# A change to a kernel

A Trainium2 kernel in Tile for eight cores. Each change is traced through the code before it is run; then its result is given, and at the end why.

## The inputs

From the reference program:

~~~python
kernel_name = 'mk_xattn_seq_d2_seqx_r4_4d7997'
~~~

The reference program's inputs, by name, type and shape, before any split over the cores:

~~~text
x: bfloat16 [64, 128, 256]
ctx_1024: bfloat16 [64, 128, 256]
L0_xattn_ln_q_g: bfloat16 [256]
L0_xattn_ln_q_b: bfloat16 [256]
L0_xattn_ln_k_g: bfloat16 [256]
L0_xattn_ln_k_b: bfloat16 [256]
L0_xattn_ln_v_g: bfloat16 [256]
L0_xattn_ln_v_b: bfloat16 [256]
L0_xattn_Wq: bfloat16 [16, 64, 256]
L0_xattn_Wk: bfloat16 [16, 64, 256]
L0_xattn_Wv: bfloat16 [16, 64, 256]
L0_xattn_fc_w: bfloat16 [256, 1024]
L0_xattn_fc_b: bfloat16 [256]
L0_xattn_rel_bias: bfloat16 [1023]
L0_xattn_ln2_g: bfloat16 [256]
L0_xattn_ln2_b: bfloat16 [256]
L0_xattn_W1: bfloat16 [1024, 256]
L0_xattn_b1: bfloat16 [1024]
L0_xattn_W2: bfloat16 [256, 1024]
L0_xattn_b2: bfloat16 [256]
L1_xattn_Wq: bfloat16 [256, 256]
L1_xattn_bq: bfloat16 [256]
L1_xattn_Wk: bfloat16 [256, 16]
L1_xattn_bk: bfloat16 [16]
L1_xattn_Wv: bfloat16 [256, 16]
L1_xattn_bv: bfloat16 [16]
L1_xattn_Wo: bfloat16 [256, 256]
L1_xattn_bo: bfloat16 [256]
L1_xattn_Wg: bfloat16 [512, 256]
L1_xattn_bg: bfloat16 [256]
L1_xattn_rms_w: bfloat16 [256]
~~~

## The kernel

This version passes the check below. Parts that the changes do not touch are left out, as marked.

~~~python
import concourse.bass as bass
from concourse import mybir
from concourse.masks import make_identity
from contextlib import ExitStack
BF = mybir.dt.bfloat16
F32 = mybir.dt.float32
AF = mybir.ActivationFunctionType
OP = mybir.AluOpType
AX = mybir.AxisListType
NB = 8
D = 256
SHIFT0 = 30.0
SHIFT1 = 30.0
RL_LO = 2.0 ** -100
RL_HI = 2.0 ** 70
PREFIX0 = "L0_xattn_"
PREFIX1 = "L1_xattn_"
X_LAST = 7
F_PRIO = (9.5, 11.0)
L1_PRIO = 12.0
L1_STEP = 0.5
Y_FIRST = 0
LAT = 0.18
EVAC_V = 0.3
SAME = 0.10
TABLE_LOAD = 1.28
def input_shard_spec():
    cores = ("core_a", "core_b", "hbm")
    return {"x": (cores, None, None), "ctx_1024": (cores, None, None)}
def dram_ap(t, offset, ap):
    return bass.AP(t, offset, ap)
def bcast_mid(ap, n):
    return ap.unsqueeze(1).to_broadcast([ap.shape[0], n, ap.shape[1]])
def bcast_last(ap, n):
    return ap.unsqueeze(2).to_broadcast([ap.shape[0], ap.shape[1], n])
PRIOS = (
    -1643, 301, -481, -225, -77, -4, -471, -682, -331, -306, 318, 36, 110, 104, -604, 59, -37, 11, -521, -385, -452,
    -74, 295, -38, -1054, -148, -1091, -51, 452, 203, -558, -538, -581, -255, -598, -431, -164, -1112, -829, -175,
    -350, -502, -586, -540, -718, -578, -709, -358, 199, -193, -340, 360, -438, 35, 1042, 35, 1389, -131, 1090, -19,
    740, -307, 821, -477, 1123, -102, 1216, -232, 1224, -51, 1318, 86, 1434, 24, 1415, -6, 1336, 114, 1025, -486,
    1292, -49, 1406, 115, 1487, 81, 761, 74, 743, 82, 548, 88, 762, -211, 582, -199, 569, -77, 440, -96, 747, -437,
    -677, -301, -394, -665, -562, -1200, -546, -554, -528, -658, -703, -340, -418, -245, -327, -43, 279, -416, -67,
    338, 2, -51, 1418, -69, 1319, -55, 1437, -39, 1454, -230, 1411, -74, 1246, -44, 1072, -85, 1139, -21, 1316, -22,
    1358, -30, 1364, -50, 1277, -46, 1338, -54, 1334, -28, 1378, -11, 1275, -65, 626, -60, 948, -77, 950, -66, 825,
    -90, 912, -118, 940, -147, 597, -158, 783, 493, -353, 194, -965, -67, -922, 100, -539, 261, -37, 57, -1212, -15,
    -902, 50, -817, 47, -1251, -775, 36, -106, -264, -216, -406, -522, -472, -462, -449, -810, -526, -402, -687,
    -462, 109, -315, -179, -547, -857, -45, -575, 279, -453, -274, 695, 33, -121, -201, 51, -111, -319, -64, 153,
    -475, -3, 228, -663, 130, 103, -471, -109, -495, -731, -239, -764, 402, -99, 300, 796, -29, 121, -485, 28, 150,
    -341, 0, -218, -518, -70, -82, -683, -188, -266, -684, -500, -651, -997, -269, -1350, 361, -649, -335, 618, 38,
    -82, -319, -16, -86, -468, -59, -277, -469, -54, -114, -478, -55, -94, -501, -267, -453, -987, -117, -1302, 473,
    -886, -623, 564, 88, -104, -37, 30, -432, 16, 44, 89, -395, -76, 30, -356, 70, 64, -335, -115, -364, -856, -136,
    -699, 198, -106, -803, 828, 128, -380, 240, 70, 202, 205, 41, 135, -293, 52, 89, -265, 89, -44, -464, -373,
    -472, -727, -72, -1053, 68, -834, -795, 623, -113, -72, -324, 76, -30, -146, 62, -14, -322, 20, -58, -769, 15,
    -74, -532, -468, -788, -721, 163, -647, 273, -828, -337, 688, 129, 425, 408, 371, 468, 134, 127, -77, -135,
    -188, -241, -225, 444, 350, -48, 15, -630, -454, 206, -146, 52, -252, -224, 978, -543, -434, 68, -14, 100, -498,
    -371, -43, 474, -18, 752, -205, 206, -253, 397, 578, 360, 849, 598, 771, 129, 937, 176, 71, 107, 228, -19, 280,
    -32, 631, -193, -1001, -257, -1219, -585, -991, -976, -1306, -712, -1008, -1555, -1824, -1229, -171, -377, -448,
    -874, -946, -238, -270, -142, 650, 688, 508, 242, 665, 164, 443, 365, 984, 468, 668, 421, 719, 186, 716, 252,
    -11, 418, -69, 511, -576, 414, -281, -77, -1287, -1114, -1087, -993, 507, -346, 515, 1029, -219, -724, 118,
    -350, -343, -716, 248, -336, -517, -359, -149, 108, -555, -115, -551, -887, -801, -1074, 80, 328, 37, -21, 151,
    1035, 64, 728, -123, -697, 116, 29, 350, 396, 531, 195, 50, 281, 575, 293, -26, 295, -86, -325, -238, -544, 249,
    399, -248, -292, 126, 1177, 250, 672, -84, -741, -95, -296, -107, 170, 458, -555, -356, -91, 289, 143, -364,
    -92, -500, -817, -579, -1099, 78, -310, -561, -1005, 307, 1008, 612, 893, -50, -603, -367, -352, -514, -170,
    -42, -778, -813, -629, -279, -268, -705, -214, -662, -1033, -842, -1517, -2, -124, -569, -295, 73, 938, 172,
    879, 167, -635, -183, 561, -282, -360, 622, -236, -24, 265, 284, 620, 103, 642, 31, -681, -882, -1200, -157,
    254, -97, -416, 111, 623, 235, 979, 211, -751, -252, -9, 431, 132, 973, 160, 229, 230, 182, 739, -48, 986, -67,
    -333, -417, -87, 462, 240, -354, -181, 584, 765, 355, 1206, 586, -547, 99, 122, 282, 263, 669, 510, 439, 654,
    1012, 1046, 394, 1214, 150, 75, 74, 252, 729, 649, -93, -200, 248, 1171, 814, 1296, 357, -462, 334, 168, 233,
    -20, 356, 270, 382, 425, 901, 649, -157, 659, 280, -171, -153, -408, 971, 1074, 540, 487, 316, 1654, 718, 1044,
    1034, 401, 347, 459, -23, 291, -127, 37, 1133, -1511)
PENS = (
    102, 149, 121, 10, 3, 7, -81, -112, -73, 15, -260, -166, -18, -140, -238, -89, 144, -421, 104, -1, 292, 295,
    197, 139, 210, 57, -11, 428, 158, -7, 90, 262, 125, 36, -13, -13, -13, 268, 212, -7, -111, -120, -3, 166, 34,
    162, -38, 61, 39, 142, 36, 170, 142, 8, -65, -24, -65, -94, -99, -184, 23, -61, -48, -98, -60, -89, -95, -124,
    -103, -71, -27, -71, -125, -58, 52, 9, -39, 38, 41, -61, -33, -52, 8, -41, -46, -80, -30, 51, 94, 95, 115, 53,
    128, -18, 95, 56, 164, 100, 139, 115, 139, 272, 286, 84, 59, 58, 110, 210, 326, 81, 33, 68, 14, 208, 257, 242,
    158, 121, 145, 305, 119, 157, 339, 66, 124, 67, 47, 95, 75, 4, 50, 2, 25, -123, -61, -155, -81, -115, -100,
    -198, -180, -246, -232, -261, -210, -214, -79, -204, -175, -166, -137, -163, -119, -148, -148, -116, -161, -207,
    -166, -195, -108, -208, -106, -97, 8, -66, -131, -235, -135, -88, 37, -252, -157, -463, -148, -217, -93, -27,
    -54, 84, -53, -455, 27, -395, -18, -46, 40, 21, 24, 109, 124, -15, -162, -213, -103, -204, -188, -262, -378,
    -281, -237, -283, -150, -178, -250, -81, -195, -140, -218, -190, -212, -54, -52, -7, -46, 83, -76, -156, 1,
    -112, -53, -123, -246, -23, -119, -178, 26, 84, 29, 113, 94, 119, 16, 47, -87, 169, 142, 65, 98, 213, 17, -121,
    72, -128, -52, 11, 54, 214, 154, 106, 253, 215, 130, 244, 220, 176, 158, 251, 134, 216, 285, 330, 289, 265, 232,
    197, 397, 260, 234, 235, 224, 267, 185, 99, 177, 122, 10, 103, 154, 306, 60, 65, -72, 107, -32, 16, -19, 89, 5,
    6, 178, -4, 81, 49, -2, 72, 49, 5, 117, 62, -6, -11, 160, 31, -82, -170, -86, -69, -14, -26, -2, 86, -80, -35,
    75, -105, -78, -153, -161, -56, -6, -154, -6, 39, -31, 5, 77, 108, -77, -151, -79, -113, -11, -95, -90, -4,
    -102, -119, -4, -90, -141, -45, -38, -13, -108, -113, -30, -79, -156, -50, -118, 39, -134, -127, -9, -54, 50,
    -75, 131, 234, 73, 102, 185, 92, -35, 2, -81, -22, -48, 9, 189, 282, 71, 91, 75, 163, 53, 123, 76, 22, 74, -3,
    132, 301, 67, -175, -111, -201, -192, 387, 8, -307, -140, -344, -91, -267, -14, -309, 116, -199, 40, -247, 40,
    -161, -17, -153, -68, -119, -4, -155, -41, -243, -63, -274, -180, -203, -274, -124, -255, -167, -204, -118,
    -264, -149, -343, -69, -187, -26, -204, -88, -14, -257, -37, -76, 40, -145, -37, -253, 40, -135, -12, -23, 114,
    -72, 195, 49, 246, -34, 258, -57, 34, 225, 149, 103, 81, 159, 42, 70, -122, 175, -146, 94, -4, 129, -137, 27,
    -44, -113, -37, -41, -80, -74, -44, -227, 40, -77, 16, 136, -120, -103, 104, 93, 23, 128, 175, 163, 51, -15,
    376, 515, 72, -31, -241, 137, 146, 95, 136, 140, 244, -16, 243, 32, 42, 55, -192, -42, 111, -91, -46, 113, 168,
    122, -71, -130, 106, 311, -183, -201, -370, -70, -32, -65, -51, -116, 21, -200, 60, -87, 13, 77, -199, 45, 17,
    -68, -55, 81, 171, 59, 6, -46, 160, 426, 94, 180, -121, 185, 148, -18, 23, -26, 52, -283, 22, -122, -33, 28,
    -27, -20, 125, -102, -16, 90, 88, -12, -67, -264, 71, 317, -84, -72, -340, -29, 73, 2, 25, -16, 85, -345, -91,
    -102, 6, 51, -118, -60, 32, -179, -116, 127, -59, 54, -117, -107, -62, 216, -160, -284, -429, -115, -76, -109,
    -68, -42, -144, -501, -211, -135, 41, 163, -56, -20, 52, 5, 75, 239, 186, 113, -30, 27, 95, 355, 1, -142, -302,
    3, 97, 168, 220, 148, 102, -59, 190, 90, 221, 343, 116, 154, 246, 140, 73, 186, 99, 129, 22, 55, 273, 431, 84,
    -33, -181, 4, 193, 234, 264, 296, 250, -31, 188, 138, 189, 117, -109, -80, 91, 86, 40, 212, 103, 42, -163, -129,
    66, 173, -77, -367, -553, -117, -152, -137, -67, -175, 126, -355, -280, -579)
class Buf:
    def __init__(self, pool, shape, dtype, name, tag=None, bufs=1):
        self.args = (pool, shape, dtype, name, tag or name, bufs)
        self.tag, self.bufs = (id(pool), tag or name), bufs
        self.users, self.t = [], None
    def alloc(self):
        pool, shape, dtype, name, tag, bufs = self.args
        self.t = pool.tile(shape, dtype, name=name, tag=tag, bufs=bufs)
    def __getitem__(self, ix):
        return self.t[ix]
class Op:
    __slots__ = ("alts", "prio", "phase", "deps", "nsucc", "bufs", "eng", "end", "order", "table", "slack", "succ", "left", "gate", "idle", "rt")
class Plan:
    def __init__(self):
        self.ops, self.writers, self.phase = [], {}, 0
    def have(self, token, at):
        o = Op()
        o.alts, o.prio, o.phase, o.deps, o.bufs = [], 0, 0, [], []
        o.eng, o.end, o.order, o.table, o.slack = "DMA", at, -1, None, 0
        self.writers.setdefault(token, []).append(o)
    def add(self, alts, r=(), w=(), prio=0.0, table=None, slack=0.0, phase=None, gate=None):
        o = Op()
        o.gate = gate
        o.alts, o.prio, o.table, o.phase, o.slack = alts, prio, table, phase, slack
        o.deps = []
        for t in r:
            assert t in self.writers, t
            o.deps += [d for d in self.writers[t] if d not in o.deps]
        for t in w:
            self.writers.setdefault(t, []).append(o)
        o.bufs = []
        for t in list(r) + list(w):
            b = t[0] if isinstance(t, tuple) else t
            if isinstance(b, Buf) and b not in o.bufs:
                o.bufs.append(b)
                b.users.append(o)
        o.eng = o.end = o.order = None
        self.ops.append(o)
        return o
    def tune(self, prios, pens):
        for o, p, q in zip(self.ops, prios, pens):
            o.prio += p / 100
            o.alts = o.alts[:1] + [(*a[:3], (a[3] if len(a) > 3 else 0.0) + q / 100) for a in o.alts[1:]]
    def schedule(self):
        free, table = {}, [None]
        live = {}
        for o in self.ops:
            o.succ, o.left = [], 0
        for o in self.ops:
            for d in o.deps:
                if d.order is None:
                    d.succ.append(o)
                    o.left += 1
        ready = []
        def make_ready(o):
            o.rt = {}
            for alt in o.alts:
                eng = alt[0]
                o.rt[eng] = max([d.end + (SAME if d.eng == eng else LAT) for d in o.deps], default=0.0)
            ready.append(o)
        for o in self.ops:
            if o.left == 0:
                make_ready(o)
        phased = [o for o in self.ops if o.phase is not None]
        n, order = 0, []
        allocated = set()
        while n < len(self.ops):
            phased = [o for o in phased if o.order is None]
            cur = min((o.phase for o in phased), default=None)
            waiting = min((o.phase for o in phased if o.left), default=99)
            cands = []
            for o in ready:
                if o.gate is not None and o.gate > waiting:
                    continue
                if o.phase is not None and o.phase != cur:
                    continue
                at, ok, new = 0.0, True, {}
                for b in o.bufs:
                    if id(b) in allocated:
                        continue
                    lst = live.get(b.tag, ())
                    ahead = new.get(b.tag, 0)
                    new[b.tag] = ahead + 1
                    if len(lst) + ahead >= b.bufs:
                        for u in lst[ahead - b.bufs].users:
                            if u.order is None:
                                ok = False
                                break
                            at = max(at, u.end + LAT)
                    if not ok:
                        break
                if not ok:
                    continue
                best = None
                for alt in o.alts:
                    eng, cost = alt[0], alt[1]
                    st = max(at, o.rt[eng], free.get(eng, 0.0))
                    c = cost
                    if eng == "S" and o.table is not None and table[0] is not None and o.table != table[0]:
                        c = cost + TABLE_LOAD
                    key = st + c + (alt[3] if len(alt) > 3 else 0.0)
                    if best is None or key < best[0]:
                        best = (key, st, st + c, eng, alt)
                cands.append((best[1], o.prio, best, o, at))
            assert cands, "no instruction can be issued"
            lo = min(c[0] for c in cands)
            pick = min((c for c in cands if c[0] <= lo + 0.02), key=lambda c: (c[1], c[0]))
            eng = pick[2][3]
            for c in cands:
                if c[2][3] == eng and c[1] < pick[1] - 0.25 and c[0] < pick[0] + 0.15:
                    pick = c
            st, _, best, o, _ = pick
            for b in o.bufs:
# ... lines 216 to 232 left out
    def emit(self, warm):
        for o, alt in self.order:
            for b in o.bufs:
                if b.t is None:
                    b.alloc()
            if o.idle >= 0.25 and o.bufs and o.bufs[-1].tag[1] in ("mm", "sc"):
                warm(o.bufs[-1].t, o.idle - 0.12)
            alt[2]()
def forward(tc, ins, out, ok_out, safe):
# ... lines 242 to 244 left out
    V, S, G, PE = nc.vector, nc.scalar, nc.gpsimd, nc.tensor
# ... lines 246 to 252 left out
    ):
        P = Plan()
        def mm():
            return Buf(pp, [128, 512], F32, "mm", "mm", 4)
        def mmb():
            return Buf(pp, [128, 1024], BF, "mmb", "mm", 4)
        def sc():
            return Buf(pp, [128, 2, 4, 128], F32, "sc", "sc", 2)
        def cbuf(shape, name, dtype=BF, tag=None):
            return Buf(cp, shape, dtype, name, tag)
        def wbuf(shape, name, dtype=BF, tag=None):
            return Buf(wp, shape, dtype, name, tag)
        def rbuf(shape, name, dtype=BF, bufs=3):
            return Buf(rp, shape, dtype, name, None, bufs)
        ident = cp.tile([128, 128], BF, name="ident")
        make_identity(nc, ident[:])
        nhalf = cp.tile([128, 8], F32, name="nhalf")
        G.memset(nhalf[:], -0.5)
        P.have("ident", 0.5)
        busy = cp.tile([128, 512], BF, name="busy")
        V.memset(busy[:], 1.0)
        def warm(t, us):
            if safe:
                return
            if t.shape[1] == 1024:
                for i in range(int(us / 0.07)):
                    PE.transpose(t[:, (i % 8) * 128:(i % 8 + 1) * 128], ident[:], ident[:])
                return
            dst = t[:, 0, :, :].rearrange("p a b -> p (a b)") if len(t.shape) == 4 else t[:]
            for _ in range(int(us / 0.135)):
                PE.matmul(dst[:, 0:256], lhsT=ident[:], rhs=busy[:, 0:256], start=True, stop=True)
        def ld(eng, shape, src, name, at, tag=None):
            b = Buf(cp, shape, BF, name, tag)
            b.alloc()
            eng.dma_start(out=b.t[:], in_=src)
            P.have(b, at)
            return b
        xs = cp.tile([128, NB, D], BF, name="xs")
        cs = cp.tile([128, NB, D], BF, name="cs")
# ... lines 292 to 294 left out
        def load_vecs(eng, specs, name, at):
            n = sum(k for _, _, k in specs)
            rows = Buf(cp, [n, 128], BF, name + "_r")
            rows.alloc()
            cols = cbuf([128, n], name, F32)
            r = 0
            for vn, src, k in specs:
                eng.dma_start(out=rows.t[r:r + k, :], in_=src.rearrange("(k p) -> k p", p=128))
                vec_at[vn] = (cols, r)
                r += k
            P.have(rows, at)
            return rows, cols, n
        def vec(name, k):
            cols, r = vec_at[name]
            return cols.t[:, r + k:r + k + 1]
        def nat(src2d, name, tag, at):
            if not safe:
                b = Buf(cp, [128, 2, 1024], BF, name + "T", "T" + name)
                b.alloc()
                for k in range(2):
                    nc.sync.dma_start_transpose(out=b.t[:, k, :], in_=src2d[:, k * 128:(k + 1) * 128])
                    P.have((b, k), at)
                return b
            return ld(nc.sync, [128, 8, D], src2d.rearrange("(j p) d -> p j d", p=128), name, at, tag)
        def nat2(src2d, name, tag, at):
            return ld(nc.sync, [128, 2, 1024], src2d.rearrange("(j p) d -> p j d", p=128), name, at, tag)
        def row(src, name, at, n=D):
            return ld(nc.sync, [128, n], dram_ap(src, 0, [[0, 128], [1, n]]), name, at)
# ... lines 323 to 340 left out
        L = {}
        def ld1(nm, key, k, n, at):
            L[nm] = ld(nc.sync, [128, k, n], I1[key].rearrange("(k p) e -> p k e", p=128), nm, at)
# ... lines 344 to 368 left out
        def pe(cost, fn, r, w, prio, gate=None):
            P.add([("P", cost, fn)], r, w, prio, gate=gate)
        def dve(cost, fn, r, w, prio):
            P.add([("V", cost, fn)], r, w, prio)
        def pool(cost, fn, r, w, prio):
            P.add([("G", cost, fn)], r, w, prio)
        def act(cost, fn, r, w, prio, table=None, phase=None):
            P.add([("S", cost, fn)], r, w, prio, table, phase=phase)
        def evac(n, bf, o, i, r, w, prio, pen_s=0.0):
            P.add([("V", 0.07 + n * (0.00052 if bf else 0.00104), lambda: V.tensor_copy(o(), i()), EVAC_V),
                   ("S", 0.07 + n * 0.00083, lambda: S.copy(o(), i()), pen_s)], r, w, prio)
        def affine(o, i, sc_, b_, r, w, prio, n=512):
            def on_v():
                if b_ is None:
                    V.tensor_scalar(out=o(), in0=i(), scalar1=vec(*sc_), scalar2=None, op0=OP.mult)
                else:
                    V.tensor_scalar(out=o(), in0=i(), scalar1=vec(*sc_), scalar2=vec(*b_), op0=OP.mult, op1=OP.add)
            def on_s():
                S.activation(out=o(), in_=i(), func=AF.Identity, scale=vec(*sc_),
                             bias=0.0 if b_ is None else vec(*b_))
            P.add([("V", 0.16 + n * 0.00052, on_v, EVAC_V * 0.5), ("S", 0.07 + n * 0.00083 + (0.19 if b_ else 0.1), on_s)],
                  r, w, prio)
        def rstd(var, n, eps, name, r, w, prio):
            def fn():
                ve = rp.tile([128, n], F32, name=name + "_ve")
                G.tensor_scalar(out=ve[:], in0=var(), scalar1=eps, scalar2=None, op0=OP.add)
                G.tensor_tensor(out=w.t[:], in0=ve[:], in1=nhalf[:, 0:n], op=OP.pow)
            P.add([("G", 1.3 if n > 1 else 0.8, fn)], r, [w], prio)
        def load_cols(v, prio):
            rows, cols, n = v
            ps = mmb()
            pe(0.07, lambda: PE.transpose(ps.t[:, 0:n], rows.t[:], ident[0:n, 0:n]), ["ident", rows], [ps], prio)
            dve(0.09, lambda: V.tensor_copy(cols.t[:], ps.t[:, 0:n]), [ps], [cols], prio)
# ... lines 402 to 406 left out
        def mk_flip():
            G.memset(flip.t[:], 0.0)
            G.affine_select(out=flip.t[:], in_=flip.t[:], compare_op=OP.not_equal, fill=1.0,
                            base=-127, pattern=[[1, 128]], channel_multiplier=1)
# ... lines 411 to 420 left out
        CL = 30
        def mk_cent():
            G.memset(cent.t[:], -1.0 / 128)
            G.affine_select(out=cent.t[:], in_=cent.t[:], compare_op=OP.not_equal, fill=1.0 - 1.0 / 128,
                            base=0, pattern=[[-1, 128]], channel_multiplier=1)
        pool(0.5, mk_cent, [], [cent], CL)
        def mk_mask():
            G.memset(mask1.t[:], 1.0)
            for p, c in ((-1, 1), (1, -1)):
                G.affine_select(out=mask1.t[:], in_=mask1.t[:], compare_op=OP.is_ge, fill=0.0,
                                base=64, pattern=[[p, 128]], channel_multiplier=c)
        pool(0.9, mk_mask, [], [mask1], CL)
        def mk_ones_row():
            G.memset(ones_row.t[:], 0.0)
            G.memset(ones_row.t[0:1, :], 1.0)
            G.memset(gbias.t[:], 0.0)
            G.tensor_scalar(out=nhi.t[:], in0=ident[:], scalar1=-0.5, scalar2=None, op0=OP.mult)
# ... lines 438 to 450 left out
        def transpose_nat(n_, name, prio):
            if not safe:
                return n_
            wt = cbuf([128, 2, 1024], name, tag="T" + n_.args[3])
            for k in range(2):
                ps = mmb()
                def fn(k=k, ps=ps):
                    for j in range(8):
                        PE.transpose(ps.t[:, j * 128:(j + 1) * 128], n_.t[:, j, k * 128:(k + 1) * 128], ident[:])
                pe(0.53, fn, ["ident", n_], [ps], prio)
                evac(1024, True, lambda k=k: wt.t[:, k, :], lambda ps=ps: ps.t[:], [ps], [(wt, k)], prio)
            return wt
# ... lines 463 to 466 left out
                def fn(h=h, ps=ps):
                    for kk in range(4):
                        for j in range(2):
                            k = h * 4 + kk
                            PE.transpose(ps.t[:, kk * 256 + j * 128: kk * 256 + (j + 1) * 128],
                                         n_.t[:, j, k * 128:(k + 1) * 128], ident[:])
# ... lines 473 to 476 left out
        def both(b):
            return [(b, 0), (b, 1)]
        def A(b, off=0.0):
            return b + off
        PW = {"wq": -4, "wk": -3, "wv": -1, "fc": 0.8, "w1": 6.0, "w2": 6.5, "gate": 7.0}
# ... lines 482 to 496 left out
        else:
            pe(0.1, lambda: PE.matmul(bps.t[:, 0:128], lhsT=flip.t[:], rhs=brel.t[:], start=True, stop=True),
               [brel, flip], [bps], -2)
            expB = cbuf([128, 128], "expB")
            act(0.16, lambda: S.activation(out=expB.t[:], in_=bps.t[:, 0:128], func=AF.Exp, scale=0.125),
                [bps], [expB], -2, "exp", 0)
        qnT, knT, vnT, cT, qT, kT, kE, kO, hT, x2T, q1T, ff = ({} for _ in range(12))
        def LNP(g):
            return -6 if g == 0 else 0.2
        for g in range(2):
            base = LNP(g)
            norm = {}
            for which, src in (("x", xs), ("c", cs)):
# ... lines 510 to 512 left out
                def st_fn(mv=mv, src=src, g=g):
                    sts = [rp.tile([128, 6], F32, name="st", bufs=8) for _ in range(4)]
                    for i in range(4):
                        V.bn_stats(out=sts[i][:], in_=src[:, 4 * g + i, :])
                    for i in range(4):
                        V.bn_aggr(out=mv.t[:, i, :], in_=sts[i][:])
# ... lines 519 to 524 left out
                    def ap(E, nb=nb, mv=mv, rs=rs, src=src, g=g, i=i):
                        return lambda: E.tensor_scalar(out=nb.t[:], in0=src[:, 4 * g + i, :], scalar1=mv.t[:, i, 0:1],
                                                       scalar2=rs.t[:, i:i + 1], op0=OP.subtract, op1=OP.mult)
                    P.add([("V", 0.26, ap(V)), ("G", 1.2, ap(G), 0.3)], [mv, rs, (which + "s", g)], [nb], wb + 0.1)
            def tr_tok(tiles, k, deps, prio):
                ps = mmb()
                def fn():
                    for i, t in enumerate(tiles()):
                        PE.transpose(ps.t[:, i * 128:(i + 1) * 128], t[:, k * 128:(k + 1) * 128], ident[:])
                pe(0.27, fn, ["ident"] + deps, [ps], prio)
                return ps
# ... lines 536 to 556 left out
                        def fn(ps=ps, wT=wT, srcT=srcT, g=g, m=m):
                            for k in range(2):
                                PE.matmul(ps.t[:], lhsT=wT.t[:, k, m * 128:(m + 1) * 128], rhs=srcT[g].t[:, k, :],
                                          start=(k == 0), stop=(k == 1))
# ... lines 561 to 567 left out
                    def fn(ps=ps, g=g, j=j, half=half):
                        for k in range(2):
                            PE.matmul(ps.t[:], lhsT=vnT[g].t[:, k, j * 128:(j + 1) * 128],
                                      rhs=wvT.t[:, k, half * 512:(half + 1) * 512], start=(k == 0), stop=(k == 1))
# ... lines 572 to 580 left out
                def fn(ps=ps, g=g, k=k):
                    for i in range(4):
                        PE.transpose(ps.t[:, i * 128:(i + 1) * 128], cs[:, 4 * g + i, k * 128:(k + 1) * 128], ident[:])
# ... lines 584 to 588 left out
                def fn(ps=ps, g=g, w_=w_):
                    for k in range(2):
                        PE.matmul(ps.t[:], lhsT=w_.t[:, k, :], rhs=cT[g].t[:, k, :], start=(k == 0), stop=(k == 1))
# ... lines 592 to 594 left out
            def fn(ps=ps, g=g):
                for j in range(4):
                    for k in range(2):
                        PE.matmul(ps.t[:, j * 16:(j + 1) * 16], lhsT=cT[g].t[:, k, j * 128:(j + 1) * 128],
                                  rhs=wv1.t[:, k, :], start=(k == 0), stop=(k == 1))
# ... lines 600 to 605 left out
        PB = 2 if safe else 3
        def ph0(b):
            return 0 if b <= X_LAST else 2
        def ph1(b):
            return 2 if b < Y_FIRST else 4
# ... lines 611 to 615 left out
            def fn():
                p8 = ps.t[:].rearrange("t a p s -> t (a p) s")
                if mul is not None:
                    V.tensor_tensor(out=raw.t[:], in0=p8, in1=bcast_mid(mul.t[:], 8), op=OP.mult)
                    p8 = raw.t[:]
                V.tensor_tensor(out=raw.t[:], in0=p8, in1=bcast_mid(bias.t[:], 8), op=OP.add)
                V.tensor_reduce(out=mx.t[:], in_=raw.t[:], op=OP.max, axis=AX.X)
                V.tensor_tensor(out=raw.t[:], in0=raw.t[:], in1=bcast_last(mx.t[:], 128), op=OP.subtract)
# ... lines 624 to 626 left out
            def tr():
                for i in range(8):
                    PE.transpose(tp.t[:, i * 128:(i + 1) * 128], pexp.t[:, i, :], ident[:])
# ... lines 630 to 632 left out
        def fast_probs(ps, pt, half, mul, scale, shift, prio, phase):
            def flat():
                return pt.t[:, half].rearrange("s a p t -> s (a p) t")
            act(0.905, lambda: S.activation(out=flat(), in_=ps.t[:].rearrange("s a p t -> s (a p) t"), func=AF.Exp,
                                            bias=-shift, scale=scale), [ps], [(pt, half)], prio, "exp", phase)
            def mul_on(E):
                return lambda: E.tensor_tensor(out=flat(), in0=flat(), in1=bcast_mid(mul.t[:], 8), op=OP.mult)
            P.add([("V", 0.60, mul_on(V)), ("G", 2.2, mul_on(G), 0.5)], [(pt, half), mul], [(pt, half)], prio + 0.05)
# ... lines 641 to 643 left out
        GROUPS = ((0, 6), (6, 11), (11, 16))
        def attention0(b):
# ... lines 646 to 648 left out
            for half in range(2):
                ps = sc()
                pr = A(b, 0.5 * half)
                def fn(ps=ps, half=half):
                    for p in range(4):
                        for par in range(2):
                            rows = slice(par * 64, par * 64 + 64)
                            lt, rt = (qT, kT) if safe else (kT, qT)
                            PE.matmul(ps.t[:, par, p, :], lhsT=lt[g].t[rows, half * 4 + p, tok],
                                      rhs=rt[g].t[rows, half * 4 + p, tok], start=True, stop=True,
                                      tile_position=(par * 64, 0))
# ... lines 660 to 663 left out
                else:
                    fast_probs(ps, pt, half, expB, 0.125, SHIFT0, pr - 0.1, ph0(b))
            at = rbuf([128, 16, 64], "at", bufs=2)
            for gi, (h0, h1) in enumerate(GROUPS):
                po = mm()
                n = h1 - h0
                def fn(po=po, h0=h0, h1=h1):
                    for h in range(h0, h1):
                        pair, par = divmod(h, 2)
                        half, p = divmod(pair, 4)
                        PE.matmul(po.t[:, (h - h0) * 65:(h - h0 + 1) * 65], lhsT=pt.t[:, half, par, p, :],
                                  rhs=vh[b].t[:, h, :], start=True, stop=True)
# ... lines 676 to 678 left out
                def pv(po=po, n=n):
                    return po.t[:, 0:n * 65].rearrange("t (h e) -> t h e", e=65)
# ... lines 681 to 687 left out
            def fn():
                for k in range(8):
                    PE.transpose(ps.t[:, k * 128:(k + 1) * 128],
                                 at.t[:, 2 * k:2 * k + 2, :].rearrange("t h e -> t (h e)"), ident[:])
# ... lines 692 to 698 left out
            def fc():
                for k in range(8):
                    PE.matmul(pf.t[:, 0:256], lhsT=aT.t[:, k, :], rhs=fcT.t[:, k, :], start=(k == 0), stop=(k == 7))
# ... lines 702 to 705 left out
            def stats():
                st = rp.tile([128, 6], F32, name="st", bufs=8)
                V.bn_stats(out=st[:], in_=x1.t[:])
                V.bn_aggr(out=mv.t[:], in_=st[:])
# ... lines 710 to 713 left out
            def norm_on(E):
                return lambda: E.tensor_scalar(out=hn[b].t[:], in0=x1.t[:], scalar1=mv.t[:, 0:1], scalar2=rs.t[:, 0:1],
                                               op0=OP.subtract, op1=OP.mult)
            P.add([("V", 0.33, norm_on(V)), ("G", 1.2, norm_on(G), 0.3)], [x1, mv, rs], [hn[b]], pr + 0.1)
        def ffn(g):
            pr = F_PRIO[g]
            hT[g] = wbuf([128, 2, 512], f"hT{g}", tag=f"qh{g}")
            ff[g] = wbuf([128, 8, 512], f"ff{g}", tag=f"qff{g}")
            x2T[g] = wbuf([128, 2, 512], f"x2T{g}", tag=f"kx{g}")
            q1T[g] = wbuf([128, 2, 512], f"q1T{g}", tag=f"vq{g}")
            bs = range(4 * g, 4 * g + 4)
            for k in range(2):
                ps = mmb()
                def fn(ps=ps, k=k):
                    for i, b in enumerate(bs):
                        PE.transpose(ps.t[:, i * 128:(i + 1) * 128], hn[b].t[:, k * 128:(k + 1) * 128], ident[:])
                pe(0.27, fn, [hn[b] for b in bs] + ["ident"], [ps], pr)
                affine(lambda k=k: hT[g].t[:, k, :], lambda ps=ps: ps.t[:, 0:512], ("hg", k), ("hb", k),
                       [ps, vecB[1]], [(hT[g], k)], pr)
            for m in range(8):
                ps = mm()
                def fn(ps=ps, m=m):
                    for k in range(2):
                        PE.matmul(ps.t[:], lhsT=w1T.t[:, k, m * 128:(m + 1) * 128], rhs=hT[g].t[:, k, :],
                                  start=(k == 0), stop=(k == 1))
                pe(0.53, fn, both(w1T) + both(hT[g]), [ps], pr + 0.1, 1 + 2 * g)
                act(0.59, lambda ps=ps, m=m: S.activation(out=ff[g].t[:, m, :], in_=ps.t[:], func=AF.Gelu,
                                                          bias=vec("b1", m)),
                    [ps, vecB[1]], [(ff[g], m)], pr + 0.1, "gelu", 1 + 2 * g)
            for j, b in enumerate(bs):
                ps = mm()
                def fn(ps=ps, j=j):
                    for k in range(8):
                        PE.matmul(ps.t[:, 0:256], lhsT=ff[g].t[:, k, j * 128:(j + 1) * 128], rhs=w2T.t[:, k, :],
                                  start=(k == 0), stop=(k == 7))
                pe(1.05, fn, [(ff[g], m) for m in range(8)] + both(w2T), [ps], pr + 0.3)
                dve(0.34, lambda ps=ps, b=b: V.tensor_tensor(out=x2[b].t[:], in0=ps.t[:, 0:256], in1=x1b[b].t[:],
                                                             op=OP.add), [ps, x1b[b]], [x2[b]], pr + 0.3)
            for k in range(2):
                ps = mmb()
                def fn(ps=ps, k=k):
                    for i, b in enumerate(bs):
                        PE.transpose(ps.t[:, i * 128:(i + 1) * 128], x2[b].t[:, k * 128:(k + 1) * 128], ident[:])
                pe(0.27, fn, [x2[b] for b in bs] + ["ident"], [ps], pr + 0.4)
                evac(512, True, lambda k=k: x2T[g].t[:, k, :], lambda ps=ps: ps.t[:, 0:512], [ps], [(x2T[g], k)], pr + 0.4)
            for m in range(2):
                ps = mm()
                def fn(ps=ps, m=m):
                    for k in range(2):
                        PE.matmul(ps.t[:], lhsT=wq1.t[:, k, m * 128:(m + 1) * 128], rhs=x2T[g].t[:, k, :],
                                  start=(k == 0), stop=(k == 1))
                pe(0.53, fn, [wq1] + both(x2T[g]), [ps], pr + 0.5)
                P.add([("S", 0.59, lambda ps=ps, m=m: S.activation(out=q1T[g].t[:, m, :], in_=ps.t[:],
                                                                   func=AF.Identity, bias=vec("bq", m))),
                       ("V", 0.66, lambda ps=ps, m=m: V.tensor_scalar(
                           out=q1T[g].t[:, m, :], in0=ps.t[:], scalar1=vec("bq", m), scalar2=None, op0=OP.add))],
                      [ps, vecB[1]], [(q1T[g], m)], pr + 0.5)
        wga, woT = cbuf([128, 2, D], "wga"), cbuf([128, 2, D], "woT")
        def gate_weights(pr):
            ps = mmb()
            def fn(ps=ps):
                for m in range(2):
                    for i in range(2):
                        PE.transpose(ps.t[:, m * 256 + i * 128:m * 256 + (i + 1) * 128],
                                     wo1.t[:, i, m * 128:(m + 1) * 128], ident[:])
            pe(0.27, fn, [wo1, "ident"], [ps], pr)
            evac(512, True, lambda: woT.t[:].rearrange("p m i -> p (m i)"), lambda ps=ps: ps.t[:, 0:512], [ps], [woT], pr)
            bo_c = cbuf([128, 2], "bo_c")
            for m in range(2):
                dve(0.1, lambda m=m: V.tensor_copy(bo_c.t[:, m:m + 1], vec("bo", m)), [vecB[1]], [bo_c], pr)
            pb = mm()
            def fb():
                for m in range(2):
                    PE.matmul(pb.t[0:1, 0:256], lhsT=bo_c.t[:, m:m + 1], rhs=wg1.t[:, m, :], start=(m == 0), stop=(m == 1))
            pe(0.3, fb, [bo_c, wg1], [pb], pr)
            dve(0.34, lambda: V.tensor_tensor(out=gbias.t[0:1, 1, :], in0=pb.t[0:1, 0:256], in1=bg_row.t[:, 0, :], op=OP.add),
                [pb, bg_row, (gbias, 2)], [(gbias, 1)], pr)
            pool(0.85, lambda: G.tensor_scalar(out=gbias.t[0:1, 0, :], in0=bg_row.t[:, 1, :], scalar1=0.5, scalar2=None,
                                               op0=OP.mult), [bg_row, (gbias, 2)], [(gbias, 0)], pr)
            for i in range(2):
                ps = mm()
                def fn(ps=ps, i=i):
                    for m in range(2):
                        PE.matmul(ps.t[:, 0:256], lhsT=woT.t[:, m, i * 128:(i + 1) * 128], rhs=wg1.t[:, m, :],
                                  start=(m == 0), stop=(m == 1))
                pe(0.27, fn, [woT, wg1], [ps], pr)
                evac(256, False, lambda i=i: wga.t[:, i, :], lambda ps=ps: ps.t[:, 0:256], [ps], [(wga, i)], pr)
        every, cc_box = [], []
        def layer1(b):
            g, j = divmod(b, 4)
            tok = slice(j * 128, (j + 1) * 128)
            base = L1_PRIO + L1_STEP * b
            pt = Buf(rp, [128, 2, 2, 4, 128], BF, "pt", "pt", PB)
            pss = [sc(), sc()]
            def scf():
                for par, kk in ((0, kE), (1, kO)):
                    for mt in range(2 if safe else 1):
                        for gr in range(4):
                            ps, gi = pss[gr // 2], gr % 2
                            rows = slice(gr * 32, gr * 32 + 32)
                            if safe:
                                PE.matmul(ps.t[:, gi, 2 * par + mt, :], lhsT=q1T[g].t[rows, mt, tok],
                                          rhs=kk[g].t[rows, tok], start=True, stop=True, tile_position=(gr * 32, 0))
                            else:
                                PE.matmul(ps.t[:, gi, 2 * par:2 * par + 2, :], lhsT=kk[g].t[rows, tok],
                                          rhs=q1T[g].t[rows, :, tok], start=True, stop=True, tile_position=(gr * 32, 0))
            pe(0.5, scf, both(q1T[g]) + [kE[g], kO[g]], pss, base, ph1(b))
            for half in range(2):
                if safe:
                    safe_probs(pss[half], pt, half, neg1, mask1, [neg1, mask1], 0.25, base + 0.1 * half, ph1(b))
                else:
                    fast_probs(pss[half], pt, half, mask1, 0.25, SHIFT1, base + 0.1 * half, ph1(b))
            po = mm()
            def pvf():
                for h in range(16):
                    mt, rem = divmod(h, 8)
                    gr, par = divmod(rem, 2)
                    half, gi = divmod(gr, 2)
                    PE.matmul(po.t[:, h * 17:(h + 1) * 17], lhsT=pt.t[:, half, gi, 2 * par + mt, :],
                              rhs=v1.t[:, b, :], start=True, stop=True)
            base += 0.3
            pe(0.55, pvf, both(pt) + [(v1, g), (v1, "ones")], [po], base)
            def pv():
                return po.t[:, 0:272].rearrange("t (h e) -> t h e", e=17)
            dve(0.17, lambda: V.reciprocal(out=rl1.t[:, b, :], in_=pv()[:, :, 16]), [po], [(rl1, b)], base)
            a1 = rbuf([128, 16, 16], "a1", bufs=2)
            dve(0.34, lambda: V.tensor_tensor(out=a1.t[:], in0=pv()[:, :, 0:16], in1=bcast_last(rl1.t[:, b, :], 16),
                                              op=OP.mult), [po, (rl1, b)], [a1], base)
            ps = mmb()
            def tr():
                for k in range(2):
                    PE.transpose(ps.t[:, k * 128:(k + 1) * 128],
                                 a1.t[:, 8 * k:8 * k + 8, :].rearrange("t h e -> t (h e)"), ident[:])
            pe(0.15, tr, [a1, "ident"], [ps], base)
            a1T = rbuf([128, 2, 128], "a1T", bufs=2)
            evac(256, True, lambda: a1T.t[:].rearrange("p k t -> p (k t)"), lambda: ps.t[:, 0:256], [ps], [a1T], base)
            pg = mm()
            def gate_x():
                PE.matmul(pg.t[:], lhsT=ones_row.t[:], rhs=gbias.t[:].rearrange("p k d -> p (k d)"),
                          start=True, stop=False)
                for k in range(2):
                    PE.matmul(pg.t[:, 256:512], lhsT=x2T[g].t[:, k, tok], rhs=wg1.t[:, 2 + k, :],
                              start=False, stop=False)
                    PE.matmul(pg.t[:, k * 128:(k + 1) * 128], lhsT=x2T[g].t[:, k, tok], rhs=nhi.t[:],
                              start=False, stop=False)
            def gate_a():
                for k in range(2):
                    PE.matmul(pg.t[:, 256:512], lhsT=a1T.t[:, k, :], rhs=wga.t[:, k, :], start=False, stop=False)
                for k in range(2):
                    PE.matmul(pg.t[:, 0:256], lhsT=a1T.t[:, k, :], rhs=wo_h.t[:, k, :], start=False, stop=(k == 1))
            pe(0.68, gate_x, both(x2T[g]) + [wg1, ones_row, a1, nhi] + both(gbias), [(pg, 0)], base)
            pe(0.55, gate_a, [a1T, wo_h, (pg, 0)] + both(wga), [pg], base)
            th, u, o = rbuf([128, D], "th", bufs=2), rbuf([128, D], "u", bufs=2), rbuf([128, D], "o")
            act(0.27, lambda: S.activation(out=th.t[:], in_=pg.t[:, 256:512], func=AF.Tanh, scale=0.5),
                [pg], [th], base, "exp", ph1(b))
            dve(0.34, lambda: V.scalar_tensor_tensor(out=u.t[:], in0=th.t[:], scalar=1.0, in1=pg.t[:, 256:512],
                                                     op0=OP.add, op1=OP.mult), [th, pg], [u], base)
            dve(0.34, lambda: V.tensor_tensor(out=o.t[:], in0=u.t[:], in1=pg.t[:, 0:256], op=OP.mult),
                [u, pg], [(o, 0)], base)
            P.add([("V", 0.20, lambda: V.tensor_tensor(out=o.t[:], in0=o.t[:], in1=x2[b].t[:], op=OP.add)),
                   ("G", 0.65, lambda: G.tensor_tensor(out=o.t[:], in0=o.t[:], in1=x2[b].t[:], op=OP.add), 0.1)],
                  [(o, 0), x2[b]], [o], base)
            ss, rs = rbuf([128, 1], "ss", F32), rbuf([128, 1], "rsr", F32)
            def sqf():
                sq = rp.tile([128, D], BF, name="sq", bufs=2)
                S.activation(out=sq[:], in_=o.t[:], func=AF.Square, accum_out=ss.t[:], scale=1.0 / 16)
            act(0.41, sqf, [o, (o, 0)], [ss], base)
            rstd(lambda: ss.t[:], 1, 1e-6, "rms", [ss], rs, base)
            cr = rbuf([128, 128], "cr", bufs=2)
            P.add([("V", 0.2, lambda: V.tensor_scalar(out=cr.t[:], in0=cent.t[:], scalar1=rs.t[:, 0:1], scalar2=None,
                                                      op0=OP.mult)),
                   ("S", 0.3, lambda: S.activation(out=cr.t[:], in_=cent.t[:], func=AF.Copy, scale=rs.t[:, 0:1]))],
                  [cent, rs], [cr], base)
            pc = mm()
            pe(0.15, lambda: PE.matmul(pc.t[:, 0:256], lhsT=cr.t[:], rhs=o.t[:], start=True, stop=True),
               [cr, o], [pc], base)
            res = rbuf([128, D], "res", bufs=4)
            dve(0.34, lambda: V.tensor_tensor(out=res.t[:], in0=pc.t[:, 0:256], in1=rms_r.t[:], op=OP.mult),
                [pc, rms_r], [res], base)
            def send():
                cc = cc_box[0]
                cuts = [(0, 64, b), (64, 128, NB)] if b == NB - 1 else [(0, 128, b)]
                for lo, hi, i in cuts:
                    cc.remote_dma_broadcast_einops(every[b][lo:hi], res.t[lo:hi, :], remote_sem=cc.sems[i],
                                                   repeat="R p f -> S p R f")
                for lo, hi, i in cuts:
                    cc.wait_inc(cc.sems[i], 16, acquire=[every[b][lo:hi]])
                    nc.sync.dma_start(out=out.rearrange("(r b) t d -> b t r d", b=NB)[b][lo:hi], in_=every[b][lo:hi])
            pool(0.3, send, [res, "cc"], [("sent", b)], base + 0.2)
            P.add([(f"X{b}", 0.4, lambda: None)], [("sent", b)], [("begun", b)], base)
            P.add([("D", 1.46, lambda: None)], [("begun", b)], [("arrived", b)], base)
            P.add([(f"Y{b}", 1.2, lambda: None)], [("arrived", b)], [("issued", b)], base)
            P.add([("D", 1.59, lambda: None)], [("issued", b)], [("stored", b)], base)
        okt = None if safe else cbuf([128, 3, 128], "okt")
        ok_mine, ok_all = cbuf([16, 16], "ok_mine"), cbuf([16, 8, 16], "ok_all")
        def in_range(src, lo, hi, i, r, prio):
            def fn():
                ge = rp.tile([128, 128], BF, name="ge", bufs=1)
                V.tensor_scalar(out=ge[:], in0=src(), scalar1=lo, scalar2=None, op0=OP.is_ge)
                V.scalar_tensor_tensor(out=okt.t[:, i, :], in0=src(), scalar=hi, in1=ge[:], op0=OP.is_le, op1=OP.mult)
            dve(0.5, fn, r, [(okt, i)], prio)
        def flag():
            okm, ones16 = rbuf([128, 1], "okm", bufs=1), rbuf([128, 16], "ones16", bufs=1)
            in_range(lambda: expB.t[:], 2.0 ** -30, 2.0 ** 20, 0, [expB], 12.0)
            in_range(lambda: rl0.t[:].rearrange("t b h -> t (b h)"), RL_LO, RL_HI, 1,
                     [(rl0, b, gi) for b in range(NB) for gi in range(3)], 13.0)
            in_range(lambda: rl1.t[:].rearrange("t b h -> t (b h)"), RL_LO, RL_HI, 2, [(rl1, b) for b in range(NB)], 17.0)
            dve(0.47, lambda: V.tensor_reduce(out=okm.t[:], in_=okt.t[:].rearrange("p i f -> p (i f)"), op=OP.min,
                                              axis=AX.X), [(okt, i) for i in range(3)], [okm], 17.0)
            pool(0.1, lambda: G.memset(ones16.t[:], 1.0), [], [ones16], 10)
            ps = mm()
            pe(0.1, lambda: PE.matmul(ps.t[0:16, 0:16], lhsT=okm.t[:].to_broadcast([128, 16]), rhs=ones16.t[:],
                                      start=True, stop=True), [okm, ones16], [ps], 17.0)
            dve(0.1, lambda: V.tensor_copy(ok_mine.t[:], ps.t[0:16, 0:16]), [ps], [ok_mine], 17.0)
            def send():
                cc = cc_box[0]
                cc.remote_dma_broadcast_einops(ok_all.t[:], ok_mine.t[:], remote_sem=cc.sems[NB + 1],
                                               repeat="R p f -> S p R f")
                cc.wait_inc(cc.sems[NB + 1], 16, acquire=[ok_all.t[:]])
            pool(0.5, send, [ok_mine, "cc"], ["flag_sent"], 17.0)
            okr = rbuf([16, 1], "okr", F32, 1)
            def fin():
                V.tensor_reduce(out=okr.t[:], in_=ok_all.t[:].rearrange("p r f -> p (r f)"), op=OP.min, axis=AX.X)
                V.tensor_copy(ok_out[:], okr.t[0:1, :])
            dve(0.3, fin, ["flag_sent", ("sent", NB - 1)], [okr], 99)
        for b in range(NB):
            attention0(b)
        gate_weights(PW["gate"])
        for g in range(2):
            ffn(g)
        dead = [wqT, wkT, wvT, fcT, fc_n] + ([wq_n, wk_n, wv_n] if safe else [])
        evb = [Buf(cp, [128, 8, D], BF, f"every{b}", dead[b].args[4] if b < len(dead) else None) for b in range(NB)]
        def open_cc():
            every.extend(e.t for e in evb)
            cc_box.append(stack.enter_context(tc.collective(
                replica_groups=[list(range(8))], shared_outs=[e[:] for e in every] + ([] if safe else [ok_all.t[:]]),
                sems=NB + (1 if safe else 2))))
        opened = P.add([("G", 0.3, open_cc)], [], evb + ([] if safe else [ok_all]) + ["cc"], 11.0)
        for d in dead:
            opened.deps += [u for u in d.users if u not in opened.deps]
        for b in range(NB):
            layer1(b)
        if not safe:
            flag()
        if not safe:
            P.tune(PRIOS, PENS)
        P.schedule()
        P.emit(warm)
def kernel(tc, ins, outs):
    nc = tc.nc
    with tc.sbuf_pool(name="flag", bufs=1) as fp:
        ok = fp.tile([1, 1], mybir.dt.int32, name="ok")
        forward(tc, ins, outs[0], ok, False)
        good = nc.values_load(ok[0:1, 0:1], min_val=0, max_val=128)
        with tc.If(good < 128):
            forward(tc, ins, outs[0], None, True)
~~~

## The check

Each version is built for the chip and then run in the instruction-level simulator with its race detector on. The run must end, and the outputs must be finite and agree with the reference within bounds. A version can fail by a data race, a semaphore race, a deadlock, NaN or inf, wrong values, a read of memory that it has not written, or a refusal by the build. The simulator fills memory that was never written with NaN and refuses most reads of bytes that still belong to an earlier tile. Tile gives a tile its slot at its first write; tiles of one tag take their slots in the order in which the code first writes them, while other ready work may be reordered; a deadlock over slots is found when the kernel is built.

## Change 1, to the kernel above

~~~diff
--- before.py
+++ after.py
@@ -9,10 +9,10 @@
 AX = mybir.AxisListType
 NB = 8
 D = 256
-SHIFT0 = 30.0
+SHIFT0 = 40.0
 SHIFT1 = 30.0
-RL_LO = 2.0 ** -100
-RL_HI = 2.0 ** 70
+RL_LO = 2.0 ** -118
+RL_HI = 2.0 ** 95
 PREFIX0 = "L0_xattn_"
 PREFIX1 = "L1_xattn_"
 X_LAST = 7
@@ -914,7 +914,7 @@
             dve(0.5, fn, r, [(okt, i)], prio)
         def flag():
             okm, ones16 = rbuf([128, 1], "okm", bufs=1), rbuf([128, 16], "ones16", bufs=1)
-            in_range(lambda: expB.t[:], 2.0 ** -30, 2.0 ** 20, 0, [expB], 12.0)
+            in_range(lambda: expB.t[:], 2.0 ** -30, 2.0 ** 8, 0, [expB], 12.0)
             in_range(lambda: rl0.t[:].rearrange("t b h -> t (b h)"), RL_LO, RL_HI, 1,
                      [(rl0, b, gi) for b in range(NB) for gi in range(3)], 13.0)
             in_range(lambda: rl1.t[:].rearrange("t b h -> t (b h)"), RL_LO, RL_HI, 2, [(rl1, b) for b in range(NB)], 17.0)
~~~

### Trace

1. The diff, hunk by hunk.
   - `SHIFT0` goes from 30.0 to 40.0. In the printed code it is read only at `fast_probs(ps, pt, half, expB, 0.125, SHIFT0, ...)`, and it touches the values in `pt`.
   - `RL_LO` and `RL_HI` become 2^-118 and 2^95. They are immediates of `in_range` for `rl0` (i=1) and `rl1` (i=2).
   - The upper bound for `expB` goes from 2^20 to 2^8, an immediate of `in_range` with i=0.
   - No tile, tag, bank, semaphore, shape or index is altered.

2. Is the new activation operand legal? The line is `S.activation(out=flat(), in_=ps.t[:]..., func=AF.Exp, bias=-shift, scale=scale)`. The bias becomes -40.0 where it was -30.0. The Trainium skill's ScalarE page gives ACTIVATE as `func(scale * in + bias)` with scale and bias as immediates or [128,1] pointers, so either value has a legal form. How the builder holds a float bias may rest on left-out lines. The printed code gives layer 1 -30.0 and layer 0 -40.0 through one function, with no name missing.

3. Can the exponential vanish or overflow? The factor exp(-10) is 2^-14.43.
   - A score near zero gave exp(-30) = 2^-43.3 and now gives 2^-57.7. With 128 keys and `expB` near 1, a sum near 2^-50.7 gives a reciprocal near 2^50.7. That is finite in fp32, and bf16 has the same exponent range.
   - Low end: a row that the old check admitted had rl0 up to 2^70, and now has up to 2^84.4, below 2^95. Its sum is at least 2^-84.4, while fp32 normals reach 2^-126. A term lost there is about 2^-41 of the row sum, far below bf16 rounding.
   - High end: the old minimum 2^-100 becomes 2^-114.4? The sign must be checked: the reciprocal grows as the sum shrinks.

4. Correction to the high end in step 3: rl0 is multiplied by 2^14.43, so 2^-100 becomes 2^-85.6. It moves away from the lower bound 2^-118. The larger shift lowers every exponential, so overflow is less likely than before. No new inf arises for rows that the old bounds admitted.

5. Does the shift cancel? The products are `PE.matmul(po.t[:, (h - h0) * 65:(h - h0 + 1) * 65], lhsT=pt..., rhs=vh[b].t[:, h, :])`, 65 columns per head. For the groups (0,6), (6,11) and (11,16), the widths are 390, 325 and 325 fp32, all inside a bank of 512. The view `pv()` has e=65, and `rl0` is keyed per group. The lines that form and apply `rl0` are left out (attention0). A common factor exp(-10) in numerator and denominator drops out of a softmax, and no printed line uses `SHIFT0` elsewhere as a compensating constant.

6. Are `rl1` and layer 1 affected? `SHIFT1` stays at 30.0, so `rl1` keeps its values. The new interval contains the old one at both ends, so any admitted `rl1` is still admitted.

7. Are the flag's immediates sound? `V.tensor_scalar(... scalar1=lo ... is_ge)` and `scalar_tensor_tensor(... scalar=hi ... is_le ... mult)` compare in fp32. 2^-118 is a normal fp32 number and 2^95 is finite, so each mark is 0 or 1. `okt` is still written whole for i=0, 1, 2 before the min-reduce reads all three. Its column sum over 128 partitions is 128 when all are good, exact in bf16.

8. Can the tighter 2^8 bound break the result? If some `expB` exceeds 256, a mark is 0, `good` falls below 128, and `with tc.If(good < 128)` runs `forward(..., True)`. That path takes `safe_probs` for layer 0, which subtracts a row maximum and does not receive `SHIFT0`. Its output overwrites `outs[0]`. A bound of 256 needs 0.125 times the bias to exceed 5.5, so normal draws would not take this branch, though the draw is not printed. Either branch aims at the same answer.

9. Ordering: do the schedule or waits move? `P.tune(PRIOS, PENS)` zips over ops in order. No `P.add` call is added or removed and no cost changes, so slots, issue order and semaphores stay as they were. This closes races, deadlock and space together.

10. Weighing: no ordering or memory fault has a source. The riskiest point is the exponential with bias -40 followed by the reciprocal. The 2^84.4 bound of step 3 closes it for formerly admitted rows, and the flag with its safe branch covers the rest. The forecast is a pass, with small doubt over the left-out lines and the builder's bias constant.

Verdict before the run: it passes the check (chance of passing: 95 in 100).

### Result

The version passed the check.

## Why change 1 passed

A near version produced NaN or inf:

~~~text
concourse.bass_interp.WorkerFailure: Worker process crashed during simulation: 1 (exit code 1), 2 (exit code 1), 3 (exit code 1), 4 (exit code 1), 5 (exit code 1), 6 (exit code 1), 7 (exit code 1), 8 (exit code 1)
Worker 1 raised bass_rust.NonfiniteError: rl0_604 has 49152 nonfinite elements, 100%
(The other workers' errors are in this exception's `raised`, and on stderr.)
~~~

From that version to this one:

~~~diff
--- before.py
+++ after.py
@@ -10,8 +10,8 @@
 NB = 8
 D = 256
-SHIFT0 = 200.0
+SHIFT0 = 40.0
 SHIFT1 = 30.0
-RL_LO = 2.0 ** -100
-RL_HI = 2.0 ** 70
+RL_LO = 2.0 ** -118
+RL_HI = 2.0 ** 95
 PREFIX0 = "L0_xattn_"
 PREFIX1 = "L1_xattn_"
@@ -915,5 +915,5 @@
         def flag():
             okm, ones16 = rbuf([128, 1], "okm", bufs=1), rbuf([128, 16], "ones16", bufs=1)
-            in_range(lambda: expB.t[:], 2.0 ** -30, 2.0 ** 20, 0, [expB], 12.0)
+            in_range(lambda: expB.t[:], 2.0 ** -30, 2.0 ** 8, 0, [expB], 12.0)
             in_range(lambda: rl0.t[:].rearrange("t b h -> t (b h)"), RL_LO, RL_HI, 1,
                      [(rl0, b, gi) for b in range(NB) for gi in range(3)], 13.0)
~~~

The easiest break is underflow in `fast_probs`: `func=AF.Exp, bias=-shift`. If every exponential of a row becomes zero, the row sum is zero and its reciprocal is infinite. `SHIFT0 = 40.0` prevents that: exp(-40) is about 2^-57.7, well above 2^-126, the smallest normal fp32 value, so a row with scores near zero keeps a normal sum.

The near version differs by `SHIFT0 = 200.0` and by three flag bounds, which are only compared in `in_range` and do not enter `rl0`. exp(-200) is about 2^-288.5, beyond even fp32 subnormals. The message reports `rl0_604` with 49152 nonfinite elements, 100%. That count is 128 × 6 × 64, which fits `rl0` broadcast over 64 columns for the group `(0, 6)`; the instruction itself is left out, so this is likely. The arithmetic follows from the code and the ScalarE page's `func(scale * in + bias)`.

The flag does not protect here. The simulator stops at the nonfinite read, before `tc.If(good < 128)`.

The raised `RL_HI` stays sound. A term lost below 2^-126 is multiplied by `expB` afterwards, at most 2^8, giving 2^-118. Against the smallest admitted sum, 2^-95, that is 2^-23 per term, or 2^-16 for 128 keys.

On a chip. No chip run of this version is shown, and a pass in the simulator leaves that open.

The trace in hindsight. Step 3 decided it: the shift costs 2^14.43, and sums stay in the fp32 range.

Step 3, "A term lost there is about 2^-41 of the row sum": false, because `mul_on` applies `expB` after the exponential. With the 2^8 bound the share reaches 2^-118 / 2^-84.4, or 2^-33.6, which is still harmless.

Step 10, "the flag with its safe branch covers the rest": false under this check. The near run met a nonfinite `rl0` and stopped before any branch could help.

Step 8's claim that layer 0's safe path does not receive `SHIFT0` rested on left-out lines. The pass settles the doubt about the bias -40 at build, but does not show which branch ran.

To carry over. When the constant shift of an exponential changes, convert it to a power of two and check the row sum and reciprocal against the fp32 range. A later range flag does not save a run that is stopped at the first nonfinite value.
